# A change to a kernel

A Trainium2 kernel in Tile for eight cores. Each change is traced through the code before it is run; then its result is given, and at the end why.

## The inputs

From the reference program:

~~~python
kernel_name = 'mk_seq_preln_d1_jaxref_r4_06a885'
_drawn_inputs = setup_float32
def setup_float32(seed: int=0):
    np.random.seed(seed)
    _w = jnp.asarray
    def _L0_attn_setup():
        import jax, jax.numpy as jnp
        import numpy as np
        D_MODEL = 256
        H = 4
        DK = 128
        DV = 64
        EPS = 1e-05
        SCALE = DK ** (-0.5)
        def _delta_rule(q, k, v, beta):
            b = q.shape[0]
            qt = jnp.moveaxis(q, 1, 0)
            kt = jnp.moveaxis(k, 1, 0)
            vt = jnp.moveaxis(v, 1, 0)
            bt = jnp.moveaxis(beta, 1, 0)
            S0 = jnp.zeros((b, H, DK, DV), q.dtype)
            def step(S, inp):
                q_t, k_t, v_t, b_t = inp
                pred = jnp.einsum('bhk,bhkv->bhv', k_t, S)
                delta = (v_t - pred) * b_t[..., None]
                S = S + k_t[..., :, None] * delta[..., None, :]
                o_t = jnp.einsum('bhk,bhkv->bhv', q_t, S)
                return (S, o_t)
            _, o = jax.lax.scan(step, S0, (qt, kt, vt, bt))
            return jnp.moveaxis(o, 0, 1)
        key = jax.random.key(0)
        ks = jax.random.split(key, 8)
        w = lambda k, i, o: jax.random.normal(k, (i, o), jnp.float32) * 2.0 ** (-2.5) * (6.0 / (i + o)) ** 0.5 * 2
        return {'x': jax.random.normal(ks[0], (2, 1024, D_MODEL), jnp.float32), 'Wq': w(ks[1], D_MODEL, H * DK), 'Wk': w(ks[2], D_MODEL, H * DK), 'Wv': w(ks[3], D_MODEL, H * DV), 'Wb': w(ks[4], D_MODEL, H), 'Wg': w(ks[5], D_MODEL, H * DV), 'Wo': w(ks[6], H * DV, D_MODEL), 'norm_w': jnp.ones((DV,), jnp.float32)}
    _L0_attn_in = _L0_attn_setup()
    def _L0_ffn_setup():
        import jax, jax.numpy as jnp
        import numpy as np
        B, S, D, E, K = (4, 512, 256, 8, 2)
        H = 4 * D
        key = jax.random.key(0)
        k0, k1, k2, k3 = jax.random.split(key, 4)
        x = jax.random.normal(k0, (B, S, D), dtype=jnp.float32)
        router_w = jax.random.normal(k1, (E, D), dtype=jnp.float32) * 0.02
        w1 = jax.random.normal(k2, (E, H, D), dtype=jnp.float32) * 0.02
        w2 = jax.random.normal(k3, (E, D, H), dtype=jnp.float32) * 0.02
        return {'x': x, 'router_w': router_w, 'w1': w1, 'w2': w2}
    _L0_ffn_in = _L0_ffn_setup()
    _d = {'L0_attn_x': _L0_attn_in['x'], 'L0_attn_Wq': _L0_attn_in['Wq'], 'L0_attn_Wk': _L0_attn_in['Wk'], 'L0_attn_Wv': _L0_attn_in['Wv'], 'L0_attn_Wb': _L0_attn_in['Wb'], 'L0_attn_Wg': _L0_attn_in['Wg'], 'L0_attn_Wo': _L0_attn_in['Wo'], 'L0_attn_norm_w': _L0_attn_in['norm_w'], 'L0_ffn_router_w': _L0_ffn_in['router_w'], 'L0_ffn_w1': _L0_ffn_in['w1'], 'L0_ffn_w2': _L0_ffn_in['w2']}
    _x0 = _d['L0_attn_x']
    _d['L0_attn_x'] = jax.random.normal(jax.random.fold_in(jax.random.key(0), 1), (8, 512, 256), dtype=_x0.dtype)
    del _x0
    return _d
def setup_float32(seed=0):
    import zlib
    import numpy as np
    out = dict(_drawn_inputs(seed))
    spreads = {'L0_attn_norm_w': (1.0, 0.2)}
    factors = {}
    for name, (base, spread) in spreads.items():
        noise = np.random.default_rng([zlib.crc32(name.encode()), seed]).standard_normal(out[name].shape)
        drawn = base * np.exp(spread * noise) if base else spread * noise
        out[name] = jnp.asarray(drawn.astype(out[name].dtype))
    for name, factor in factors.items():
        out[name] = (out[name] * factor).astype(out[name].dtype)
    return out
def setup_inputs():
    return {k: jnp.asarray(v).astype(jnp.bfloat16) for k, v in setup_float32(0).items()}
~~~

## The kernel

This version passes the check below.

~~~python
import numpy as np
import concourse.bass as bass
import concourse.tile as tile
from concourse import mybir
from concourse.kernels.custom_comms.operand import DstId, remote_transfer
from concourse.libnrt import PhysicalAddress, get_dma_mask_from_physical, logical_to_physical_core_id
BF = mybir.dt.bfloat16
F32 = mybir.dt.float32
F16 = mybir.dt.float16
U16 = mybir.dt.uint16
U32 = mybir.dt.uint32
I32 = mybir.dt.int32
ACT = mybir.ActivationFunctionType
OP = mybir.AluOpType
AX = mybir.AxisListType
H, DK, DV, E, CAP = 4, 128, 64, 8, 96
NCH = 4
NS = E * CAP // 128
NHF = 2
NXI = 4
NARM = 256
NEX = 3
S0 = NEX * CAP // 128
def input_shard_spec():
    return {"L0_attn_x": (("core_a", "core_b", "hbm"), None, None)}
class Sched:
    def __init__(self, banks):
        self.free = {}
        self.done = {}
        self.banks = [(0.0, b) for b in banks]
        self.ready = []
        self.parked = {}
        self.seq = 0
        self.now = 0.0
    def add(self, gen, prio=0.0, t=0.0, lag=0.0):
        self.ready.append([t, prio, self.seq, gen, None, 0, lag])
        self.seq += 1
    def sig(self, key, extra=0.0):
        self.done[key] = self.now + extra
    def give(self, bank):
        self.banks.append((self.now, bank))
        self.cur[5] = 0
    def start(self, g):
        t, req = g[0], g[4]
        if req is None:
            return t, None
        kind = req[0]
        if kind == "wait":
            for k in req[1]:
                if k not in self.done:
                    return None, None
                t = max(t, self.done[k])
            return t, None
        if kind in ("bank", "PEB"):
            if len(self.banks) <= (2 if g[1] >= 1 else 0):
                return None, None
            b = min(self.banks)
            t = max(t, b[0])
            return (t if kind == "bank" else max(t, self.free.get("PE", 0.0))), b
        if kind == "any":
            best = None
            for e, d in req[1].items():
                s = max(t, self.free.get(e, 0.0))
                if best is None or s + d < best[0]:
                    best = (s + d, s, e, d)
            return best[1], best
        return max(t, self.free.get(kind, 0.0)), None
    def run(self):
        while self.ready:
            best = None
            for g in self.ready:
                s, x = self.start(g)
                if s is None:
                    continue
                key = (max(s, g[0] + (min(g[1], 0.0) if g[5] else g[1])) + g[6], g[1], g[2])
                if best is None or key < best[0]:
                    best = (key, g, s, x)
            assert best is not None, "stuck"
            _, g, s, x = best
            req, send = g[4], None
            if req is not None:
                if req[0] in ("bank", "PEB"):
                    self.banks.remove(x)
                    send = x[1]
                    g[0] = s
                    if req[0] == "PEB":
                        g[5] = 1
                        self.free["PE"] = s + req[1]
                        g[0] = s + req[1] + (0.2 if len(req) < 3 else req[2])
                elif req[0] == "wait":
                    g[0] = s
                else:
                    e, d = (x[2], x[3]) if req[0] == "any" else (req[0], req[1])
                    self.free[e] = s + d
                    g[0] = s + d + (0.2 if len(req) < 3 else req[2])
                    send = e
            self.now = g[0]
            self.cur = g
            try:
                g[4] = g[3].send(send)
            except StopIteration:
                self.ready.remove(g)
def _consts():
    import ml_dtypes
    r = np.arange(128)
    bf = lambda a: np.asarray(a, np.float32).astype(ml_dtypes.bfloat16).view(np.uint16)
    cols = [np.eye(128)]
    f = [np.broadcast_to(np.arange(16), (128, 16)), r[:, None] + 128 * np.arange(4)[None, :],
         np.broadcast_to(CAP * np.arange(1, E + 1), (128, E)), np.full((128, 1), 1e-5), np.full((128, 1), 1e-12),
         np.full((128, 1), -0.5), np.full((128, 1), np.e)]
    f32 = np.ascontiguousarray(np.concatenate(f, 1).astype(np.float32)).view(np.uint16)
    first = np.ascontiguousarray(np.concatenate([bf(np.eye(128)), f32], 1))
    cols = [(r[None, :] >= r[:, None]), (r[None, :] > r[:, None]), np.ones((128, 128))]
    for s in (1, 2, 4, 8, 16, 32, 64):
        blk = r // s
        ev = r[(blk % 2) == 0]
        cols.append(blk[:, None] == (ev // s)[None, :] + 1)
    od = r[(r % 2) == 1]
    cols.append(r[:, None] == od[None, :] - 1)
    cols.append(np.broadcast_to(CAP * np.arange(E) / 128, (128, E)))
    tok = np.broadcast_to(np.arange(512), (128, 512)).astype(np.float16).view(np.uint16)
    second = np.ascontiguousarray(np.concatenate([bf(np.concatenate(cols, 1)), tok], 1))
    return first, second
def kernel(tc, ins, outs):
    nc = tc.nc
    x, out = ins["L0_attn_x"], outs[0]
    can, cbn = _consts()
    cad = nc.inline_tensor(can, name="catab")
    cbd = nc.inline_tensor(cbn, name="cbtab")
    with tc.manual_schedule(), tc.tile_pool(name="cst", bufs=1) as cst, tc.tile_pool(name="big", bufs=1) as big, \
            tc.tile_pool(name="wk", bufs=4) as wk, tc.tile_pool(name="dr", bufs=1, space=bass.MemoryType.DRAM) as dr, \
            tc.tile_pool(name="ps", bufs=1, space=bass.MemoryType.PSUM) as ps:
        xt = big.tile([128, NCH, 256], BF, name="xt")
        xr = x[0].rearrange("(c p) d -> p c d", p=128)
        ca = cst.tile([128, can.shape[1]], U16, name="ca")
        c16 = cst.tile([128, cbn.shape[1]], U16, name="c16")
        wkt = big.tile([128, 2, 512], BF, name="wkt")
        wqt = big.tile([128, 2, 512], BF, name="wqt")
        wvg = big.tile([128, 2, 512], BF, name="wvg")
        wbt = big.tile([128, 2, 4], BF, name="wbt")
        wot = big.tile([128, 2, 256], BF, name="wot")
        rwt = big.tile([8, 256], BF, name="rwt")
        nwt = big.tile([128, 1], BF, name="nwt")
        kp = lambda w: w[:, :].rearrange("(k p) n -> p k n", p=128)
        nw2 = ins["L0_attn_norm_w"][:].rearrange("(p o) -> p o", o=1)
        nc.sync.dma_start(xt[:, 0], xr[:, 0])
        nc.scalar.dma_start(xt[:, 1:4], xr[:, 1:4])
        nc.sync.dma_start(ca[:], cad[:, :])
        nc.scalar.add_instruction(mybir.InstLoadActFuncSet(
            name=nc.get_next_instruction_name(), engine=mybir.EngineType.Activation, ins=[], outs=[], act_func_set_id=6))
        nc.sync.dma_start(wkt[:], kp(ins["L0_attn_Wk"]))
        nc.sync.dma_start(wbt[:], kp(ins["L0_attn_Wb"]))
        nc.sync.dma_start(c16[:], cbd[:, :])
        nc.sync.dma_start(wqt[:], kp(ins["L0_attn_Wq"]))
        nc.sync.dma_start(wvg[:, :, 0:256], kp(ins["L0_attn_Wv"]))
        nc.sync.dma_start(wvg[:, :, 256:512], kp(ins["L0_attn_Wg"]))
        nc.sync.dma_start(wot[:], kp(ins["L0_attn_Wo"]))
        nc.sync.dma_start(rwt[:], ins["L0_ffn_router_w"][:, :])
        nc.sync.dma_start(nwt[0:64], nw2)
        nc.sync.dma_start(nwt[64:128], nw2)
        w1T = [big.tile([128, 2, 1024], BF, name=f"w1T{e}") for e in range(E)]
        w2T = [big.tile([128, 8, 256], BF, name=f"w2T{e}") for e in range(E)]
        for e in range(E):
            nc.sync.dma_start_transpose(w1T[e][:], ins["L0_ffn_w1"][e])
            nc.sync.dma_start_transpose(w2T[e][:], ins["L0_ffn_w2"][e])
        ident = ca[:, 0:128].bitcast(BF)
        cf = ca[:, 128:].bitcast(F32)
        iota8, iotah, tokc, capn, eps5, eps12 = cf[:, 0:8], cf[:, 0:NS], cf[:, 16:20], cf[:, 20:28], cf[:, 28:29], cf[:, 29:30]
        mhalf, econ = cf[:, 30:31], cf[:, 31:32]
        cb = c16[:].bitcast(BF)
        causal, triu, ones = (cb[:, i * 128:(i + 1) * 128] for i in range(3))
        maskc = {s: c16[:, 384 + 64 * i:448 + 64 * i] for i, s in enumerate((1, 2, 4, 8, 16, 32, 64))}
        mask1t = c16[:, 832:896]
        capb = cb[:, 896:904]
        iotat = c16[:, 904:1416].bitcast(F16)
        iota16 = iotat[:, 0:128]
        x1 = big.tile([128, NCH, 256], F32, name="x1")
        xd = [dr.tile([256, 256], BF, name=f"xd{i}") for i in range(2)]
        tki = [big.tile([128, NS], U32, name=f"tki{i}") for i in range(2)]
        sw = [big.tile([128, 2, NS], F32, name=f"sw{i}") for i in range(2)]
        x2T = big.tile([128, 2, 512], BF, name="x2T")
        oh = big.tile([128, NCH, 2, 8], BF, name="oh")
        fl = big.tile([128, NCH, 8], F32, name="fl")
        e8 = big.tile([128, NCH, 8], F32, name="e8")
        Z = big.tile([128, NCH], F32, name="Z")
        xhi = big.tile([128, NCH, 256], BF, name="xhi")
        mine = xhi
        xlo = big.tile([128, NCH, 256], BF, name="xlo")
        x2n = [big.tile([128, 256], BF, name=f"x2n{c}") for c in range(NCH)]
        Ag = big.tile([128, 2, NEX, CAP], BF, name="Ag")
        yT = [big.tile([128, 2, NS * 128], BF, name=f"yT{i}") for i in range(2)]
        every = big.tile([128, 7, NCH, 256], BF, name="every")
        xgT = [big.tile([128, 2, NS * 128], BF, name=f"xgT{i}") for i in range(2)]
        wv = big.tile([128, NCH, 2], F32, name="wv")
        cnt = big.tile([128, 1], I32, name="cnt")
        cnf = big.tile([128, 2], F32, name="cnf")
        xg = [[big.tile([128, 256], BF, name=f"xg{i}_{s}") if s >= (0 if i else S0) else None for s in range(NS)] for i in range(2)]
        sc = Sched([f"P{i}" for i in range(8)])
        BANK = ("bank",)
        W = lambda *k: ("wait", k)
        ANY = lambda a, v: ("any", {"ACT": a, "DVE": v})
        def pst(b, shape, name, dt=F32):
            return ps.tile(shape, dt, tag=b, bufs=1, name=name)
        def wt(shape, dt, name, bufs=4):
            return wk.tile(shape, dt, tag=name, bufs=bufs, name=name)
        def copy(e, dst, src):
            (nc.scalar.copy if e == "ACT" else nc.vector.tensor_copy)(dst, src)
        def ln(src, dst, tag, pool=False):
            st, mv, l = wt([128, 6], F32, tag + "st"), wt([128, 2], F32, tag + "mv"), wt([128, 1], F32, tag + "l")
            yield "DVE", .34
            nc.vector.bn_stats(st[:], src)
            yield "DVE", .07
            nc.vector.bn_aggr(mv[:], st[:])
            if pool:
                yield "POOL", .75
                nc.gpsimd.tensor_scalar(l[:], mv[:, 1:2], 1.0, 1e-5, OP.mult, OP.add)
                nc.gpsimd.tensor_tensor(l[:], l[:], mhalf, OP.pow)
            else:
                yield "ACT", .14
                nc.scalar.activation(l[:], mv[:, 1:2], ACT.Ln, bias=eps5)
                yield "ACT", .14
                nc.scalar.activation(l[:], l[:], ACT.Exp, scale=-0.5)
            yield "DVE", .3
            nc.vector.tensor_scalar(dst, src, mv[:, 0:1], l[:], OP.subtract, OP.mult)
        at_cm = tc.tile_pool(name="at", bufs=1)
        at = at_cm.__enter__()
        xnT = at.tile([128, 2, 512], BF, name="xnT")
        qT = at.tile([128, H, 512], BF, name="qT")
        kn = at.tile([128, NCH, 512], BF, name="kn")
        vt = at.tile([128, NCH, 256], BF, name="vt")
        gate = at.tile([128, NCH, 256], BF, name="gate")
        per = lambda n, k=NCH: [at.tile([128, H, 128], BF, name=f"{n}{c}") for c in range(k)]
        kT, Pm, Nt, WT, Dm, DT = (per(n) for n in ("kT", "Pm", "Nt", "WT", "D", "DT"))
        LV = (2, 4, 8, 16, 32, 64)
        XI = {(s, g): at.tile([128, 2, H, 128], BF, tag=f"L{g}{i}", name=f"XI{s}_{g}") for g in range(2) for i, s in enumerate(LV)}
        rwT = at.tile([128, 2, 8], BF, name="rwT")
        l1 = at.tile([128, NCH, H], F32, name="l1")
        sv = at.tile([128, NCH, H], F32, name="sv")
        sk = at.tile([128, NCH, H], F32, name="sk")
        ss = at.tile([128, NCH, H], F32, name="ss")
        oss = at.tile([128, NCH, H], F32, name="oss")
        idb = ident.unsqueeze(1).to_broadcast([128, H, 128])
        def g_pool():
            yield W("ca")
            for g in range(2):
                for c in (2 * g, 2 * g + 1):
                    yield "POOL", .55
                    nc.gpsimd.tensor_copy(Dm[c][:], idb)
                    yield "POOL", .55
                    nc.gpsimd.tensor_copy(DT[c][:], idb)
                    sc.sig(("D", c))
                for s in LV:
                    for b in range(2):
                        yield "POOL", .55
                        nc.gpsimd.tensor_copy(XI[s, g][:, b], idb)
                        sc.sig(("XI", s, 2 * g + b))
            for k in range(2):
                yield "POOL", .9
                nc.gpsimd.tensor_scalar(wot[:, k], wot[:, k], nwt[:], None, OP.mult)
            sc.sig("wo")
        def g_ln(c):
            yield W(f"x{c}")
            xn = wt([128, 256], BF, "xn")
            yield from ln(xt[:, c], xn[:], "a")
            b = yield "PEB", .21
            pt = pst(b, [128, 2, 128], "pt", BF)
            for k in range(2):
                nc.tensor.transpose(pt[:, k], xn[:, k * 128:k * 128 + 128], ident)
            yield "DVE", .2
            nc.vector.tensor_copy(xnT[:, :, c * 128:c * 128 + 128], pt[:])
            sc.give(b)
            sc.sig(("xnT", c))
        def g_beta():
            yield W("wb", *[("xnT", c) for c in range(NCH)])
            b = yield "PEB", .2
            psB = pst(b, [128, NCH, H], "psB")
            for c in range(NCH):
                for k in range(2):
                    nc.tensor.matmul(psB[:, c], xnT[:, k, c * 128:c * 128 + 128], wbt[:, k], start=k == 0, stop=k == 1)
            yield "DVE", .08
            nc.vector.tensor_scalar(l1[:], psB[:], -1.0, 44.0, OP.mult, OP.min)
            sc.give(b)
            yield "ACT", .14
            nc.scalar.activation(l1[:], l1[:], ACT.Exp)
            yield "ACT", .14
            nc.scalar.activation(l1[:], l1[:], ACT.Ln, bias=1.0)
            sc.sig("l1")
            yield "ACT", .14
            nc.scalar.activation(sv[:], l1[:], ACT.Exp, scale=-0.5)
            sc.sig("sv")
        def halves(ap, s, odd):
            return ap.rearrange("p h (b two s) -> p h b two s", two=2, s=s)[:, :, :, odd, :]
        def halves2(ap, s, odd):
            return ap.rearrange("p (b two s) -> p b two s", two=2, s=s)[:, :, odd, :]
        def mk(m, s):
            return m.rearrange("p (b s) -> p b s", s=s).unsqueeze(1).to_broadcast([128, H, 64 // s, s])
        def cmp_(ap, s):
            return ap.rearrange("p h (b s) -> p h b s", s=s)
        def g_k(c):
            cs = slice(c * 128, c * 128 + 128)
            yield W("wk", ("xnT", c))
            b = yield "PEB", .85
            pk = pst(b, [128, H, 128], "pk")
            for k in range(2):
                nc.tensor.matmul(pk[:].rearrange("p h d -> p (h d)"), xnT[:, k, cs], wkt[:, k], start=k == 0, stop=k == 1)
            sq = wt([128, 128], BF, "sq", 1)
            yield "ACT", 1.0
            for h in range(H):
                nc.scalar.activation(sq[:], pk[:, h], ACT.Square, accum_out=ss[:, c, h:h + 1])
            yield "ACT", .14
            nc.scalar.activation(sk[:, c], ss[:, c], ACT.Ln, bias=eps12)
            yield W("l1")
            yield "DVE", .07
            nc.vector.tensor_add(sk[:, c], sk[:, c], l1[:, c])
            yield "ACT", .14
            nc.scalar.activation(sk[:, c], sk[:, c], ACT.Exp, scale=-0.5)
            e = yield ANY(1.0, .6)
            if e == "ACT":
                for h in range(H):
                    nc.scalar.mul(kn[:, c, h * 128:h * 128 + 128], pk[:, h], sk[:, c, h:h + 1])
            else:
                nc.vector.tensor_tensor(kn[:, c].rearrange("p (h d) -> p h d", h=H), pk[:],
                                        sk[:, c].unsqueeze(2).to_broadcast([128, H, 128]), OP.mult)
            sc.give(b)
            b = yield "PEB", .43
            pt = pst(b, [128, H, 128], "pkt", BF)
            for h in range(H):
                nc.tensor.transpose(pt[:, h], kn[:, c, h * 128:h * 128 + 128], ident)
            yield "DVE", .33
            nc.vector.tensor_copy(kT[c][:], pt[:])
            sc.give(b)
            sc.sig(("kT", c))
            b = yield "PEB", .43
            pg = pst(b, [128, H, 128], "pg")
            for h in range(H):
                nc.tensor.matmul(pg[:, h], kT[c][:, h], kT[c][:, h])
            yield "ACT", .48
            nc.scalar.mul(Nt[c][:], pg[:], -1.0)
            sc.give(b)
            yield W(("D", c), "cb")
            yield "DVE", .34, 0.0
            nc.vector.copy_predicated(halves(Dm[c][:], 1, 0), mk(maskc[1], 1), halves(Nt[c][:], 1, 0))
            yield "DVE", .34
            nc.vector.copy_predicated(halves(DT[c][:], 1, 1), mk(mask1t, 1), halves(Nt[c][:], 1, 1))
            for s in LV:
                xi = XI[s, c // 2][:, c % 2]
                b = yield "PEB", .21
                px = pst(b, [128, H, 64], "px")
                for h in range(H):
                    nc.tensor.matmul(px[:, h], Nt[c][:, h], halves2(Dm[c][:, h], s, 0))
                yield W(("XI", s, c))
                yield "DVE", .34
                nc.vector.copy_predicated(halves(xi, s, 0), mk(maskc[s], s), cmp_(px[:], s))
                sc.give(b)
                b = yield "PEB", (.42 if s != 64 else .21)
                pd = pst(b, [128, 2, H, 64], "pd")
                if s != 64:
                    for h in range(H):
                        nc.tensor.matmul(pd[:, 0, h], DT[c][:, h], halves2(xi[:, h], s, 0))
                for h in range(H):
                    nc.tensor.matmul(pd[:, 1, h], xi[:, h], halves2(DT[c][:, h], s, 1))
                if s != 64:
                    e = yield "any", {"ACT": .26, "DVE": .33}
                    copy(e, halves(Dm[c][:], s, 0), cmp_(pd[:, 0], s))
                    t0 = sc.now
                e = yield ANY(.26, .33)
                copy(e, halves(DT[c][:], s, 1), cmp_(pd[:, 1], s))
                sc.give(b)
            sc.sig(("T", c))
            if c:
                b = yield "PEB", .43
                pw = pst(b, [128, H, 128], "pw")
                for h in range(H):
                    nc.tensor.matmul(pw[:, h], kn[:, c, h * 128:h * 128 + 128], DT[c][:, h])
                yield "ACT", .48
                nc.scalar.mul(WT[c][:], pw[:], -1.0)
                sc.give(b)
                sc.sig(("WT", c))
        def g_v(c):
            cs = slice(c * 128, c * 128 + 128)
            yield W("wv", "sv", ("xnT", c))
            b = yield "PEB", .85
            pv = pst(b, [128, 512], "pv")
            for k in range(2):
                nc.tensor.matmul(pv[:], xnT[:, k, cs], wvg[:, k], start=k == 0, stop=k == 1)
            yield "DVE", .34
            nc.vector.tensor_tensor(vt[:, c].rearrange("p (h d) -> p h d", h=H), pv[:, 0:256].rearrange("p (h d) -> p h d", h=H),
                                    sv[:, c].unsqueeze(2).to_broadcast([128, H, 64]), OP.mult)
            sc.sig(("vt", c))
            eg = wt([128, 256], F32, "eg")
            yield "ACT", .26
            nc.scalar.activation(eg[:], pv[:, 256:512], ACT.Exp, scale=-1.0)
            yield "POOL", .81
            nc.gpsimd.tensor_scalar(eg[:], eg[:], 1e19, None, OP.min)
            yield "ACT", .31
            nc.scalar.activation(eg[:], eg[:], ACT.Ln, bias=1.0)
            sg = wt([128, 256], BF, "sg")
            yield "ACT", .31
            nc.scalar.activation(sg[:], eg[:], ACT.Exp, scale=-1.0)
            yield "DVE", .34
            nc.vector.tensor_tensor(gate[:, c], pv[:, 256:512], sg[:], OP.mult)
            sc.give(b)
            sc.sig(("gate", c))
        def g_q(h):
            yield W("wq", *[("xnT", c) for c in range(NCH)])
            b = yield "PEB", .85
            pq = pst(b, [128, 512], "pq")
            for k in range(2):
                nc.tensor.matmul(pq[:], wqt[:, k, h * 128:h * 128 + 128], xnT[:, k], start=k == 0, stop=k == 1)
            e = yield ANY(.48, .6)
            if e == "ACT":
                nc.scalar.mul(qT[:, h], pq[:], DK ** -0.5)
            else:
                nc.vector.tensor_scalar(qT[:, h], pq[:], DK ** -0.5, None, OP.mult)
            sc.give(b)
            sc.sig(("q", h))
        def g_p(c):
            cs = slice(c * 128, c * 128 + 128)
            yield W(("kT", c), *[("q", h) for h in range(H)])
            b = yield "PEB", .43
            pp = pst(b, [128, H, 128], "pp")
            for h in range(H):
                nc.tensor.matmul(pp[:, h], kT[c][:, h], qT[:, h, cs])
            yield "DVE", .6
            nc.vector.tensor_tensor(Pm[c][:], pp[:], causal.unsqueeze(1).to_broadcast([128, H, 128]), OP.mult)
            sc.give(b)
            sc.sig(("P", c))
        def g_rw():
            yield W("rw")
            b = yield "PEB", .1
            pr = pst(b, [128, 2, 8], "prw", BF)
            for k in range(2):
                nc.tensor.transpose(pr[:, k], rwt[:, k * 128:k * 128 + 128], ident[0:8, 0:8])
            yield "DVE", .07
            nc.vector.tensor_copy(rwT[:], pr[:])
            sc.give(b)
            sc.sig("rwT")
        st = {}
        def g_chain():
            Sb = None
            acc = None
            for c in range(NCH):
                cs = slice(c * 128, c * 128 + 128)
                yield W(("T", c), ("vt", c))
                if c == 0:
                    bs = st["bs"] = yield BANK
                b = yield BANK
                st["po", c] = b, pst(b, [128, 2, H, 64], "ch")
                ch = st["po", c][1]
                yield "PE", .21
                for h in range(H):
                    nc.tensor.matmul(ch[:, 0, h], DT[c][:, h], vt[:, c, h * 64:h * 64 + 64], start=h == 0, stop=c == 0, skip_group_check=True)
                if c:
                    yield W(("WT", c), "Sb")
                    yield "PE", .21
                    for h in range(H):
                        nc.tensor.matmul(ch[:, 0, h], WT[c][:, h], Sb[:, h], start=False, stop=True, skip_group_check=True)
                dl = wt([128, H, 64], BF, "dl")
                yield "ACT", .26
                nc.scalar.copy(dl[:], ch[:, 0])
                if acc is None:
                    acc = st["S"] = pst(bs, [128, 512], "pS")
                    pS = acc[:, 0:256].rearrange("p (h d) -> p h d", h=H)
                Sp = Sb
                if c < NCH - 1:
                    yield "PE", .21
                    for h in range(H):
                        nc.tensor.matmul(pS[:, h], kn[:, c, h * 128:h * 128 + 128], dl[:, h], start=c == 0 and h == 0, stop=c == NCH - 2,
                                         skip_group_check=True)
                    Sb = wt([128, H, 64], BF, "Sb")
                    yield "DVE", .33
                    nc.vector.tensor_copy(Sb[:], pS)
                    sc.sig("Sb")
                    if c == NCH - 2:
                        sc.give(bs)
                yield W(("P", c))
                yield "PE", .42
                if c:
                    for h in range(H):
                        nc.tensor.matmul(ch[:, 1, h], qT[:, h, cs], Sp[:, h], start=False, stop=False, skip_group_check=True)
                for h in range(H):
                    nc.tensor.matmul(ch[:, 1, h], Pm[c][:, h], dl[:, h], start=False, stop=True, skip_group_check=True)
                sc.sig(("po", c))
        def g_post(c):
            cs = slice(c * 128, c * 128 + 128)
            yield W(("po", c), ("gate", c), "wo", "rwT")
            b, ch = st["po", c]
            po = ch[:, 1]
            osq = wt([128, 64], BF, "osq", 1)
            yield "ACT", .79
            for h in range(H):
                nc.scalar.activation(osq[:], po[:, h], ACT.Square, accum_out=oss[:, c, h:h + 1])
            if c < 2:
                yield "ACT", .14
                nc.scalar.activation(oss[:, c], oss[:, c], ACT.Ln, scale=1.0 / DV, bias=eps5)
                yield "ACT", .14
                nc.scalar.activation(oss[:, c], oss[:, c], ACT.Exp, scale=-0.5)
            else:
                yield "POOL", .8
                nc.gpsimd.tensor_scalar(oss[:, c], oss[:, c], 1.0 / DV, 1e-5, OP.mult, OP.add)
                nc.gpsimd.tensor_tensor(oss[:, c], oss[:, c], mhalf.to_broadcast([128, H]), OP.pow)
            og = wt([128, H * 64], BF, "og")
            if c != 1:
                yield "POOL", .7
                gv = gate[:, c].rearrange("p (h d) -> p h d", h=H)
                nc.gpsimd.tensor_tensor(gv, gv, oss[:, c].unsqueeze(2).to_broadcast([128, H, 64]), OP.mult)
                yield "DVE", .34
                nc.vector.tensor_tensor(og[:].rearrange("p (h d) -> p h d", h=H), po, gv, OP.mult)
            else:
                yield "DVE", .78
                for h in range(H):
                    hs = slice(h * 64, h * 64 + 64)
                    nc.vector.scalar_tensor_tensor(og[:, hs], po[:, h], oss[:, c, h:h + 1], gate[:, c, hs], OP.mult, OP.mult)
            sc.give(b)
            b = yield "PEB", .21
            pt = pst(b, [128, 2, 128], "pot", BF)
            for k in range(2):
                nc.tensor.transpose(pt[:, k], og[:, k * 128:k * 128 + 128], ident)
            ogT = wt([128, 2, 128], BF, "ogT")
            e = yield ANY(.26, .2)
            copy(e, ogT[:], pt[:])
            sc.give(b)
            b = yield "PEB", .6
            pa = pst(b, [128, 256], "pa")
            nc.tensor.matmul(pa[:], ident, xt[:, c], start=True, stop=False)
            for k in range(2):
                nc.tensor.matmul(pa[:], ogT[:, k], wot[:, k], start=False, stop=k == 1)
            xn = x2n[c]
            yield from ln(pa[:], xn[:], "f", c >= 2)
            st["pa", c] = b, pa
            sc.sig(("pa", c))
            nc.sync.dma_start(xd[c // 2][c % 2 * 128:c % 2 * 128 + 128, :], xn[:])
            b = yield "PEB", .21
            pt = pst(b, [128, 2, 128], "pxt", BF)
            for k in range(2):
                nc.tensor.transpose(pt[:, k], xn[:, k * 128:k * 128 + 128], ident)
            e = yield ANY(.26, .2)
            copy(e, x2T[:, :, cs], pt[:])
            sc.give(b)
            b = yield "PEB", .05
            pl = pst(b, [128, 8], "pl")
            for k in range(2):
                nc.tensor.matmul(pl[:, 0:8], x2T[:, k, cs], rwT[:, k], start=k == 0, stop=k == 1)
            mx, ix = wt([128, 8], F32, "mx"), wt([128, 8], U16, "ix")
            yield "DVE", .08
            nc.vector.max(mx[:], pl[:, 0:8])
            yield "DVE", .08
            nc.vector.max_index(ix[:], mx[:], pl[:, 0:8])
            sc.give(b)
            yield "DVE", .09, 0.0
            nc.vector.tensor_tensor(oh[:, c], ix[:, 0:2].unsqueeze(2).to_broadcast([128, 2, 8]),
                                    iota8.unsqueeze(1).to_broadcast([128, 2, 8]), OP.is_equal)
            sc.sig(("oh", c), .2)
            if c < 2:
                nm = wt([128, 1], F32, "nm")
                yield "DVE", .07
                nc.vector.tensor_scalar(nm[:], mx[:, 0:1], -1.0, None, OP.mult)
                yield "ACT", .3
                nc.scalar.activation(e8[:, c], mx[:], ACT.Exp, bias=nm[:], accum_out=Z[:, c:c + 1])
            else:
                yield "DVE", .08
                nc.vector.tensor_scalar(e8[:, c], mx[:], mx[:, 0:1], None, OP.subtract)
                yield "POOL", .6
                nc.gpsimd.tensor_tensor(e8[:, c], econ.to_broadcast([128, 8]), e8[:, c], OP.pow)
                yield "DVE", .08
                nc.vector.tensor_reduce(Z[:, c:c + 1], e8[:, c], AX.X, OP.add)
            sc.sig(("e8", c))
        def g_hilo(c):
            yield W(("pa", c))
            b, pa = st["pa", c]
            yield "ACT", .26
            nc.scalar.copy(x1[:, c], pa[:])
            sc.give(b)
            yield "POOL", .35
            nc.gpsimd.tensor_copy(xhi[:, c], x1[:, c])
            yield "POOL", .62
            nc.gpsimd.tensor_tensor(xlo[:, c], x1[:, c], xhi[:, c], OP.subtract)
            sc.sig(("hilo", c))
        def g_sw():
            yield W(("e8", 0), ("e8", 1), *[("gate", c) for c in range(NCH)], *[("kT", c) for c in range(NCH)])
            yield "ACT", 1.3
            nc.scalar.add_instruction(mybir.InstLoadActFuncSet(
                name=nc.get_next_instruction_name(), engine=mybir.EngineType.Activation, ins=[], outs=[], act_func_set_id=10))
            sc.sig("gelu")
        def g_route(hf):
            c0, c1 = 2 * hf, 2 * hf + 2
            n = 2
            cr = slice(c0, c1)
            yield W(*[("oh", c) for c in range(c0, c1)])
            b = yield "PEB", .3
            pR = pst(b, [128, n + 1, 8], "pR")
            for c in range(n):
                m = 2 * (c + 1)
                for i in range(m):
                    nc.tensor.matmul(pR[:, c], ones if i < 2 * c else triu, oh[:, c0 + i // 2, i % 2], start=i == 0, stop=False)
                nc.tensor.matmul(pR[:, c], ones, capb, start=False, stop=True)
            for i in range(2 * n):
                nc.tensor.matmul(pR[:, n], ones, oh[:, c0 + i // 2, i % 2], start=i == 0, stop=i == 2 * n - 1)
            pr = pR[:, 0:n]
            if hf == 0:
                sel = wt([128, n, NEX], F32, "sel", 1)
                yield "DVE", .08, 0.0
                nc.vector.tensor_add(sel[:], oh[:, cr, 0, 0:NEX], oh[:, cr, 1, 0:NEX])
                yield "DVE", .08
                nc.vector.scalar_tensor_tensor(sel[:], pr[:, :, 0:NEX], 1.0, sel[:], OP.add, OP.mult)
                for c in range(n):
                    for e in range(NEX):
                        yield "DVE", .13, 0.0
                        nc.vector.tensor_scalar(Ag[:, c, e], iotat[:, e * CAP + 1:e * CAP + CAP + 1], sel[:, c, e:e + 1], None, OP.is_equal)
                    sc.sig(("A", c), .2)
            yield "DVE", .08
            nc.vector.tensor_tensor(fl[:, cr], pr, capn.unsqueeze(1).to_broadcast([128, n, 8]), OP.is_ge)
            rb = wt([128, n, 8], F32, "rb", 2)
            yield "DVE", .08
            nc.vector.scalar_tensor_tensor(rb[:], fl[:, cr], 8192.0, pr, OP.mult, OP.add)
            yield "DVE", .08, 0.0
            nc.vector.tensor_reduce(cnf[:, hf:hf + 1], pR[:, n], AX.X, OP.max)
            sc.give(b)
            tmp, slot = wt([128, n, 2, 8], F32, "tmp", 2), wt([128, n, 2], F32, "slot", 2)
            hi, lo = wt([128, n, 2], I32, "hi", 2), wt([128, n, 2], F32, "lo", 2)
            yield "DVE", .1
            nc.vector.tensor_tensor(tmp[:], oh[:, cr], rb[:].unsqueeze(2).to_broadcast([128, n, 2, 8]), OP.mult)
            yield "DVE", .1
            nc.vector.tensor_reduce(slot[:], tmp[:], AX.X, OP.add)
            yield "DVE", .08
            nc.vector.tensor_scalar(hi[:], slot[:], 1.0 / 128, -0.498046875, OP.mult, OP.add)
            yield "DVE", .08
            nc.vector.scalar_tensor_tensor(lo[:], hi[:], -128.0, slot[:], OP.mult, OP.add)
            Lo, Hi, HV = wt([128, n, 2, 128], F16, "Lo", 2), wt([128, n, 2, NS], F32, "Hi", 2), wt([128, n, 2, 2, NS], F16, "HV", 2)
            yield "DVE", .1, 0.0
            nc.vector.tensor_tensor(Hi[:], hi[:].unsqueeze(3).to_broadcast([128, n, 2, NS]),
                                    iotah.unsqueeze(1).unsqueeze(1).to_broadcast([128, n, 2, NS]), OP.is_equal)
            for j in range(n):
                for k in range(2):
                    e = yield "any", ({"DVE": .17, "POOL": .45} if hf == 0 else {"POOL": .45}), 0.0
                    (nc.vector if e == "DVE" else nc.gpsimd).tensor_scalar(Lo[:, j, k], iota16, lo[:, j, k:k + 1], None, OP.is_equal)
            yield W(*[("e8", c) for c in range(c0, c1)])
            yield "DVE", .3, 0.0
            nc.vector.reciprocal(Z[:, cr], Z[:, cr])
            nc.vector.tensor_tensor(HV[:, :, :, 0], Hi[:], tokc[:, 0:2].unsqueeze(2).unsqueeze(2).to_broadcast([128, n, 2, NS]), OP.mult)
            nc.vector.tensor_tensor(wv[:, cr], e8[:, cr, 0:2], Z[:, cr].unsqueeze(2).to_broadcast([128, n, 2]), OP.mult)
            yield "DVE", .12
            nc.vector.tensor_tensor(HV[:, :, :, 1], Hi[:], wv[:, cr].unsqueeze(3).to_broadcast([128, n, 2, NS]), OP.mult)
            b = yield "PEB", .15
            pI = pst(b, [128, 2, NS], "pI")
            for j in range(n):
                for k in range(2):
                    nc.tensor.matmul(pI[:].rearrange("p a s -> p (a s)"), Lo[:, j, k], HV[:, j, k].rearrange("p a s -> p (a s)"),
                                     start=j + k == 0, stop=j == n - 1 and k == 1)
            yield "DVE", .08, 0.0
            nc.vector.tensor_copy(tki[hf][:], pI[:, 0])
            sc.sig(("tki", hf), .2)
            for s in range(0 if hf else S0, NS):
                nc.gpsimd.indirect_dma_start(xg[hf][s][:], None, xd[hf][:, :], bass.IndirectOffsetOnAxis(ap=tki[hf][:, s:s + 1], axis=0))
            yield "DVE", .08
            nc.vector.tensor_copy(sw[hf][:], pI[:])
            sc.sig(("sw", hf))
            sc.give(b)
            if hf:
                yield "DVE", .08
                nc.vector.tensor_reduce(cnt[:], cnf[:], AX.X, OP.max)
                sc.sig("cnt")
        def g_load():
            yield W("cnt", ("y", 0, E - 1))
            yield "ACT", .4
            yield "DVE", .4
            yield "PE", .4
            st["worst"] = nc.values_load(cnt[0:1, 0:1], engines=[mybir.EngineType.PE, mybir.EngineType.Activation, mybir.EngineType.DVE],
                                         min_val=0, max_val=512)
        def g_mg():
            bs, xp = [], []
            yield W(("A", 1))
            for e in range(0, NEX, 2):
                bs.append((yield BANK))
            for c in range(2):
                yield W(("A", c))
                for e in range(NEX):
                    yield "PE", .15, (0.0 if c == 0 else .2)
                    if e % 2 == 0 and len(xp) <= e // 2:
                        xp.append(pst(bs[e // 2], [128, 2, 2, CAP], f"xp{e}"))
                    for k in range(2):
                        nc.tensor.matmul(xp[e // 2][:, e % 2, k], x2n[c][:, k * 128:k * 128 + 128], Ag[:, c, e], start=c + e % 2 + k == 0, stop=c == 1,
                                         skip_group_check=True)
                    if c:
                        sc.sig(("xp", e))
            for e in range(NEX):
                yield W(("xp", e))
                eng = yield "any", {"ACT": .26, "DVE": .27}, 0.0
                copy(eng, xgT[0][:, :, e * CAP:e * CAP + CAP], xp[e // 2][:, e % 2])
                if e % 2 or e == NEX - 1:
                    sc.give(bs[e // 2])
                sc.sig(("xe", e), .2)
        for k, t in (("x0", 2.5), ("x1", 2.9), ("x2", 2.9), ("x3", 2.9), ("ca", 3.1), ("wk", 4.8), ("wb", 4.9), ("cb", 6.0), ("wq", 6.6), ("wv", 7.4), ("rw", 9.0)):
            sc.done[k] = t
        sc.add(g_pool())
        for c in range(NCH):
            sc.add(g_ln(c), -1 + .1 * c)
        sc.add(g_beta(), -.2)
        for c in range(NCH):
            sc.add(g_k(c), .01 * c, lag=.7 if c > 1 else 0.0)
        for c in range(NCH):
            sc.add(g_v(c), 1.5 + .3 * c, lag=.9 if c > 1 else .3)
        for h in range(H):
            sc.add(g_q(h), 2.0, lag=.4)
        for c in range(NCH):
            sc.add(g_p(c), 2.5 + .3 * c, lag=.9 if c > 1 else .4)
        sc.add(g_rw(), 1.0)
        sc.add(g_chain(), -.5)
        for c in range(NCH):
            sc.add(g_post(c), -.4 + .1 * c if c < 2 else .1, lag=.1 if c > 1 else 0.0)
            sc.add(g_hilo(c), .3)
        sc.add(g_sw(), .1)
        sc.add(g_route(0), -.2)
        sc.add(g_route(1), 0)
        sc.add(g_mg(), -.3)
        sc.add(g_load(), .8)
        if True:
            Pts = {}
            pO = {}
            def g_gather(hf, s):
                yield W(("tki", hf))
                yield "POOL", .96, 2.2
                b = yield "PEB", .13
                pt = pst(b, [128, 2, 128], "pxg", BF)
                for k in range(2):
                    nc.tensor.transpose(pt[:, k], xg[hf][s][:, k * 128:k * 128 + 128], ident)
                e = yield ANY(.26, .2)
                f = 0 if hf else max(0, NEX * CAP - s * 128)
                copy(e, xgT[hf][:, :, s * 128 + f:s * 128 + 128], pt[:, :, f:128])
                sc.give(b)
                sc.sig(("xg", hf, s))
            def g_pt(hf):
                yield W(("sw", hf))
                for s in range(NS):
                    yield "DVE", .2, 0.0
                    if s % 4 == 0:
                        Pts[hf, s // 4] = at.tile([128, 4, 256], BF, tag=f"L{hf}{3 + s // 4}", name=f"Pt{hf}{s // 4}")
                    nc.vector.tensor_scalar(Pts[hf, s // 4][:, s % 4], iotat[:, 0:256], sw[hf][:, 0, s:s + 1], sw[hf][:, 1, s:s + 1], OP.is_equal, OP.mult)
                    sc.sig(("Pt", hf, s), .2)
            def g_exp(hf, e):
                es = slice(e * CAP, e * CAP + CAP)
                yield W(*([("xe", e)] if hf == 0 and e < NEX else [("xg", hf, s) for s in range(e * CAP // 128, -(-(e + 1) * CAP // 128))]))
                hT = at.tile([128, 8, CAP], BF, tag=f"L0{e % 3}", name="hT")
                for g in ((0, 1, 2, 3), (4, 5, 6, 7)):
                    b = yield "PEB", .208, 0.0
                    ph = pst(b, [128, 4, CAP], "ph")
                    for j, ht in enumerate(g):
                        if j == 2:
                            yield "PE", .208, 0.0
                        for k in range(2):
                            nc.tensor.matmul(ph[:, j], w1T[e][:, k, ht * 128:ht * 128 + 128], xgT[hf][:, k, es], start=k == 0, stop=k == 1)
                    sc.add(g_gelu(hf, e, g, b, ph, hT), 0, sc.now + .2)
                yield W(*[("h", hf, e, g) for g in (0, 4)])
                b = yield "PEB", .415, 0.0
                py = pst(b, [128, 2, CAP], "py")
                for d in range(2):
                    if d:
                        yield "PE", .415
                    for ht in range(8):
                        nc.tensor.matmul(py[:, d], w2T[e][:, ht, d * 128:d * 128 + 128], hT[:, ht], start=ht == 0, stop=ht == 7)
                yield "DVE", .27
                nc.vector.tensor_copy(yT[hf][:, :, es], py[:])
                sc.give(b)
                sc.sig(("y", hf, e))
            def g_gelu(hf, e, g, b, ph, hT):
                yield W("gelu")
                yield "ACT", .4
                nc.scalar.activation(hT[:, g[0]:g[-1] + 1], ph[:, 0:len(g)], ACT.Gelu)
                sc.give(b)
                sc.sig(("h", hf, e, g[0]))
            def g_seed(hf):
                yield W(("hilo", 2 * hf), ("hilo", 2 * hf + 1), ("y", hf, 0))
                b = yield BANK
                yield "PE", .53, 0.0
                pO[hf] = pst(b, [128, 2, 256], f"pO{hf}")
                for c in range(2):
                    nc.tensor.matmul(pO[hf][:, c], ident, xhi[:, 2 * hf + c], start=c == 0, stop=False, skip_group_check=True)
                    nc.tensor.matmul(pO[hf][:, c], ident, xlo[:, 2 * hf + c], start=False, stop=False, skip_group_check=True)
                sc.sig(("seed", hf))
            def g_tr(hf, s):
                yield W(*[("y", hf, e) for e in range(s * 128 // CAP, min(E, -(-(s + 1) * 128 // CAP)))])
                b = yield "PEB", .13
                pt = pst(b, [128, 2, 128], "pyt", BF)
                for k in range(2):
                    nc.tensor.transpose(pt[:, k], yT[hf][:, k, s * 128:s * 128 + 128], ident)
                ys = wk.tile([128, 256], BF, tag="ys", name="ys")
                st["ys", hf, s] = ys
                e = yield ANY(.26, .2)
                copy(e, ys[:], pt[:].rearrange("p k d -> p (k d)"))
                sc.give(b)
                sc.sig(("ys", hf, s))
            def g_comb(hf):
                yield W(("seed", hf))
                for s in range(NS):
                    yield W(("Pt", hf, s), ("ys", hf, s))
                    yield "PE", .27, (0.2 if s == NS - 1 else 0.0)
                    for c in range(2):
                        nc.tensor.matmul(pO[hf][:, c], Pts[hf, s // 4][:, s % 4, c * 128:c * 128 + 128], st["ys", hf, s][:], start=False, stop=s == NS - 1, skip_group_check=True)
                sc.sig(("fin", hf))
            for hf in range(2):
                sc.add(g_pt(hf), 2.0)
                for s in range(0 if hf else S0, NS):
                    sc.add(g_gather(hf, s), .01 * s)
                for e in range(E):
                    sc.add(g_exp(hf, e), .3 + .05 * e, lag=.2)
                sc.add(g_seed(hf), .5, lag=.2)
                for q in range(NS):
                    sc.add(g_tr(hf, q), -.1)
                sc.add(g_comb(hf), -.05)
            sc.run()
            with tc.If(st["worst"] > CAP):
                wo = big.tile([128, NCH, 2, 8], F32, name="wo")
                wov = big.tile([128, NCH, 8], F32, name="wov")
                hds = [at.tile([128, 2, 512], BF, tag=t, name=f"hd{t}") for t in ("L10", "L11", "L12", "L15")]
                hd = [hds[i // 2][:, i % 2] for i in range(8)]
                nc.vector.tensor_tensor(wo[:], oh[:], wv[:].unsqueeze(3).to_broadcast([128, NCH, 2, 8]), OP.mult)
                nc.vector.tensor_add(wov[:], wo[:, :, 0], wo[:, :, 1])
                nc.vector.tensor_mul(wov[:], wov[:], fl[:])
                rest = sorted(b for _, b in sc.banks)
                phs = [pst(b, [128, 512], f"phd{i}") for i, b in enumerate(rest[0:2])]
                pyt = [pst(b, [128, 256], f"pyd{i}") for i, b in enumerate(rest[2:6])]
                acc = lambda c: pO[c // 2][:, c % 2]
                sA, sB, sC, sD, sE = (tc.alloc_semaphore(f"ovf{i}") for i in range(5))
                with tc.tile_critical(name="overflow", done={(sE, NCH): [*pO.values(), x1, x2T, wov, *hds, *w1T, *w2T, *phs, *pyt]}):
                    for c in range(NCH):
                        nc.vector.tensor_copy(x1[:, c], acc(c)).then_inc(sD, 1)
                    for e in range(E):
                        for ht in range(8):
                            i = e * 8 + ht
                            if i >= 2:
                                nc.tensor.wait_ge(sB, i - 1)
                            for k in range(2):
                                m = nc.tensor.matmul(phs[i % 2][:], w1T[e][:, k, ht * 128:ht * 128 + 128], x2T[:, k], start=k == 0, stop=k == 1)
                            m.then_inc(sA, 1)
                            nc.scalar.wait_ge(sA, i + 1)
                            if e and ht == 0:
                                nc.scalar.wait_ge(sC, 4 * e)
                            nc.scalar.activation(hd[ht], phs[i % 2][:], ACT.Gelu).then_inc(sB, 1)
                        nc.tensor.wait_ge(sB, 8 * e + 8)
                        for c in range(NCH):
                            i = e * NCH + c
                            if e:
                                nc.tensor.wait_ge(sD, i + 1)
                            for ht in range(8):
                                m = nc.tensor.matmul(pyt[c][:], hd[ht][:, c * 128:c * 128 + 128], w2T[e][:, ht], start=ht == 0, stop=ht == 7, skip_group_check=True)
                            m.then_inc(sC, 1)
                            nc.vector.wait_ge(sC, i + 1)
                            nc.vector.wait_ge(sD, i + 1)
                            nc.vector.scalar_tensor_tensor(x1[:, c], pyt[c][:], wov[:, c, e:e + 1], x1[:, c], OP.mult, OP.add).then_inc(sD, 1)
                    nc.vector.wait_ge(sD, NCH * E + NCH)
                    for c in range(NCH):
                        nc.vector.tensor_copy(acc(c), x1[:, c]).then_inc(sE, 1)
            for c in range(NCH):
                copy("DVE" if c % 2 else "ACT", mine[:, c], pO[c // 2][:, c % 2])
            dst = out.rearrange("r (c p) d -> c p r d", p=128)
            with tc.collective(replica_groups=[list(range(8))], shared_outs=[every[:]], sems=NCH) as cc:
                for arm in tc.SwitchCoreId([mybir.EngineType.Pool, mybir.EngineType.SP, mybir.EngineType.Activation], n=NARM):
                    rank = arm.logical % 8
                    phys = [logical_to_physical_core_id(arm.logical - rank + r, arm.node_id_4, trn_type="TRN2") for r in range(8)]
                    mask = [get_dma_mask_from_physical(p, phys[0]) for p in phys]
                    to = PhysicalAddress.from_phys(phys[0])
                    if not rank:
                        cc.wait_entry_barrier(synchronizes=[])
                    for c in range(NCH):
                        if rank:
                            cc.remote_dma_fused([remote_transfer(
                                dst_ids=[DstId(rid=to.rid, pnc=to.pnc)], dma_engine_mask=mask[rank], remote_sem=cc.sems[c].sem,
                                src=mine[:, c], dst=every[:, rank - 1, c])])
                        else:
                            cc.wait_inc(cc.sems[c], sum(bin(m).count("1") for m in mask[1:]), acquire=[every[:, :, c]])
                            if c == 0:
                                nc.scalar.dma_start(out[0].rearrange("(c p) d -> p c d", p=128), mine[:])
                            nc.sync.dma_start(dst[c, :, 1:4], every[:, 0:3, c])
                            nc.scalar.dma_start(dst[c, :, 4:8], every[:, 3:7, c])
            at_cm.__exit__(None, None, None)
~~~

## The check

Each version is built for the chip and then run in the instruction-level simulator with its race detector on. The run must end, and the outputs must be finite and agree with the reference within bounds. A version can fail by a data race, a semaphore race, a deadlock, NaN or inf, wrong values, a read of memory that it has not written, or a refusal by the build. The simulator fills memory that was never written with NaN and refuses most reads of bytes that still belong to an earlier tile. Tile gives a tile its slot at its first write; tiles of one tag take their slots in the order in which the code first writes them, while other ready work may be reordered; a deadlock over slots is found when the kernel is built.

## Change 1, to the kernel above

~~~diff
--- before.py
+++ after.py
@@ -740,7 +740,12 @@
             def g_exp(hf, e):
                 es = slice(e * CAP, e * CAP + CAP)
                 yield W(*([("xe", e)] if hf == 0 and e < NEX else [("xg", hf, s) for s in range(e * CAP // 128, -(-(e + 1) * CAP // 128))]))
-                hT = at.tile([128, 8, CAP], BF, tag=f"L0{e % 3}", name="hT")
+                i = hf * E + e
+                if i:
+                    yield W(("ph", i - 1))
+                if i > 2:
+                    yield W(("py", i - 3))
+                hT = at.tile([128, 8, CAP], BF, tag=f"L0{i % 3}", name="hT")
                 for g in ((0, 1, 2, 3), (4, 5, 6, 7)):
                     b = yield "PEB", .208, 0.0
                     ph = pst(b, [128, 4, CAP], "ph")
@@ -750,6 +755,7 @@
                         for k in range(2):
                             nc.tensor.matmul(ph[:, j], w1T[e][:, k, ht * 128:ht * 128 + 128], xgT[hf][:, k, es], start=k == 0, stop=k == 1)
                     sc.add(g_gelu(hf, e, g, b, ph, hT), 0, sc.now + .2)
+                sc.sig(("ph", i))
                 yield W(*[("h", hf, e, g) for g in (0, 4)])
                 b = yield "PEB", .415, 0.0
                 py = pst(b, [128, 2, CAP], "py")
@@ -758,6 +764,7 @@
                         yield "PE", .415
                     for ht in range(8):
                         nc.tensor.matmul(py[:, d], w2T[e][:, ht, d * 128:d * 128 + 128], hT[:, ht], start=ht == 0, stop=ht == 7)
+                sc.sig(("py", i))
                 yield "DVE", .27
                 nc.vector.tensor_copy(yT[hf][:, :, es], py[:])
                 sc.give(b)
@@ -802,7 +809,7 @@
                 for s in range(0 if hf else S0, NS):
                     sc.add(g_gather(hf, s), .01 * s)
                 for e in range(E):
-                    sc.add(g_exp(hf, e), .3 + .05 * e, lag=.2)
+                    sc.add(g_exp(hf, e), .3 + .05 * e, lag=1.1)
                 sc.add(g_seed(hf), .5, lag=.2)
                 for q in range(NS):
                     sc.add(g_tr(hf, q), -.1)
~~~

### Trace

1. Hunk by hunk.
   - Hunk 1 adds `i = hf * E + e`, a wait on `("ph", i - 1)` for `i` above 0 and a wait on `("py", i - 3)` for `i` above 2. The tag of `hT` changes from `L0{e % 3}` to `L0{i % 3}` in pool `at`.
   - Hunk 2 signals `("ph", i)` after both groups' up-projection matmuls are emitted.
   - Hunk 3 signals `("py", i)` after the down-projection matmuls, before the copy into `yT`.
   - Hunk 4 raises the lag of `g_exp` from .2 to 1.1. No hardware semaphore, shape or operand changes.

2. Names. `W(("ph", i - 1))` gives `("wait", (("ph", i-1),))`, which `start` looks up in `done`. `sig` stores the same tuple form. No other generator signals "ph" or "py"; the tuples nearby are "po", "pa", "y" and "h". `i` is local to each generator, so the sixteen do not overwrite each other.

3. Do the new waits form a cycle that ends in "stuck"?
   - Trip i=0 waits only for `("xe", 0)`.
   - Trip i=3 (hf 0, e 3) waits for the gather of s=2 (288//128=2 up to 3), then ph 2 and py 0. py 0 needs `("h", 0, 0, 0)` and `("h", 0, 0, 4)`, which need "gelu" and ACT.
   - Trip i=8 (hf 1, e 0) waits for gathers of slot 0, then ph 7 and py 5.
   - Trip i=15 waits for ph 14 and py 12.
   Every edge points to a smaller `i`. The outside inputs (`tki`, `xe`, "gelu") come from `g_route`, `g_mg` and `g_sw`, none of which waits for an expert. `g_load` waits for `("y", 0, 7)`, and nothing waits for `g_load`. The graph has no cycle.

4. Can banks run out? Each expert holds two `ph` banks until its `g_gelu`, and one for `py`. The py wait admits at most three experts before "gelu" is signalled, so six banks. `g_sw` needs `gate` and `kT`, and `g_v` at priority 1.5 or more asks for more than two free banks. Could the experts hold six while a late `g_v` starves? In the old code experts 0 to 2 could hold the same six, since expert 3 needs gathers; the new order holds no more, and lag 1.1 makes them claim later. The `xe` signals follow routing of chunks 0 and 1, while `g_v` becomes ready around 8 in the model's time. The exact clock is not summed here; a small residue stays.

5. Slots of `hT`. Tags run 0,1,2,0,1,2,0,1 for hf 0, then i=8 takes L02, i=9 L00, and i=15 L00. Is the first-write order consistent? The first write of tile i is in `g_gelu`. Tile i+3 is created only after `sc.sig(("py", i))`, hence after both gelus and all sixteen down matmuls of expert i are emitted. So every reader of the old tile precedes the new tile in code, and Tile supplies the cross-engine wait at release. The boundary i=8 follows i=5 on L02, again py 5.

6. Other tenants of those tags. `XI[2,0]`, `XI[4,0]` and `XI[8,0]` use L00 to L02, and their last reads are in `g_k(0)` and `g_k(1)`, before `("T", 0)` and `("T", 1)`, on which the chain and so all routing rest. `Pt` uses L03, L04, L13, L14; `hds` use L10, L11, L12, L15. None meets `i % 3`. The size is 1536 bytes against 2048 for XI, so no growth.

7. Could the lag upset the four-slot "ys" tag? A fifth `ys` emitted before `g_comb` reads the first would wait for a later matmul. Experts now emit `y` in rising order, so `g_tr` produces s=0,1,2 in turn. `g_seed` needs `("y", hf, 0)`, at .5 plus .2, ahead of an expert at 1.1 or more. `g_comb` at -.05 follows soon. `Pt` at 2.0 depends on `sw`, ready well before. Delaying experts gives the combine more room, not less.

8. PSUM and tail. `py` is given back after its `yT` copy as before; the earlier "py" signal releases only `hT`, which that copy does not read. At the end six banks are free beside the two `pO`, as `rest[0:6]` needs. The overflow path and collective read nothing renamed.

9. Weighing. Nothing found is certain to fail; the residue is a schedule-dependent stall over banks or `ys`. The riskiest new access is the gelu write into the reused L0 slot at i=8, closed by `yield W(("py", i - 3))`. The forecast is a pass.

Verdict before the run: it passes the check (chance of passing: 90 in 100).

### Result

The version passed the check.

## Why change 1 passed

A near version deadlocked:

~~~text
concourse.bass_interp.DeadlockException: Deadlock detected!
Tile hT_1740 (needed by I-1791, InstActivation from kernel.py::768) is waiting for a slot of tag 'L01' of pool 'at' (bufs=1); all of that tag's slots are held by hT_1075.
If the tiles on a line above must be live at the same time, raise bufs= for their tag or give some of them another tag.
Core 0, ins I-1801, InstActivation from kernel.py::768 deadlocked waiting for instruction I-1791, InstActivation from kernel.py::768 to start in instruction I-1801
Core 0, ins I-1821, InstMatmult from kernel.py::760 deadlocked waiting for instruction I-1791, InstActivation from kernel.py::768 to complete in instruction I-1821
[cut]
~~~

From that version to this one:

~~~diff
--- before.py
+++ after.py
@@ -741,5 +741,10 @@
                 es = slice(e * CAP, e * CAP + CAP)
                 yield W(*([("xe", e)] if hf == 0 and e < NEX else [("xg", hf, s) for s in range(e * CAP // 128, -(-(e + 1) * CAP // 128))]))
-                hT = at.tile([128, 8, CAP], BF, tag=f"L0{e % 3}", name="hT")
+                i = hf * E + e
+                if i:
+                    yield W(("ph", i - 1))
+                if i > 2:
+                    yield W(("py", i - 3))
+                hT = at.tile([128, 8, CAP], BF, tag=f"L0{i % 3}", name="hT")
                 for g in ((0, 1, 2, 3), (4, 5, 6, 7)):
                     b = yield "PEB", .208, 0.0
@@ -751,4 +756,5 @@
                             nc.tensor.matmul(ph[:, j], w1T[e][:, k, ht * 128:ht * 128 + 128], xgT[hf][:, k, es], start=k == 0, stop=k == 1)
                     sc.add(g_gelu(hf, e, g, b, ph, hT), 0, sc.now + .2)
+                sc.sig(("ph", i))
                 yield W(*[("h", hf, e, g) for g in (0, 4)])
                 b = yield "PEB", .415, 0.0
@@ -759,4 +765,5 @@
                     for ht in range(8):
                         nc.tensor.matmul(py[:, d], w2T[e][:, ht, d * 128:d * 128 + 128], hT[:, ht], start=ht == 0, stop=ht == 7)
+                sc.sig(("py", i))
                 yield "DVE", .27
                 nc.vector.tensor_copy(yT[hf][:, :, es], py[:])
~~~

The easiest place to break was reuse of the three one-buffer tags `L00` to `L02` by sixteen `hT` tiles. Tile gives the slot at the first write, which is the `ACT.Gelu` in `g_gelu`, and frees it after the last down-projection read.

The printed diff from the near version leaves the lag alone, so that version is the kernel before the change with `lag=1.1`, still with `e % 3` and none of the new waits. Its message says an activation, I-1791, needed tag 'L01' for `hT_1740` while `hT_1075` held it. A second activation, I-1801, sat behind I-1791, and matmult I-1821 waited for I-1791 to complete. Likely the holder's remaining down matmuls stood behind that matmult on the PE queue; the message names neither those matmuls nor the two experts.

With `e % 3` the boundary is tight: hf 0 e=7 and hf 1 e=1 both use `L01`, only two experts apart. The earlier kernel had no line against this, only the order that `lag=.2` produced.

In this version `i % 3` with `yield W(("py", i - 3))` closes it. The signal follows all sixteen down matmuls of expert i-3, so the next holder's Gelu is emitted after every read of the old tile. `("ph", i - 1)` also keeps the experts' up-projections in order. The slot rule comes from the check's text and the message.

On a chip. No chip run of this version is shown, and a pass in the simulator leaves that open.

The trace in hindsight. Step 5 decided it: `py` of i-3 precedes the next tile on the tag.

Two reasons were false. Step 7: "Experts now emit `y` in rising order". No line orders the down projections of i, i+1 and i+2; only i-3 before i is forced. Step 4: "since expert 3 needs gathers". Expert 3 does need one, but `g_gather` waits for `tki`, not "gelu", so gathers did not cap the old code at six banks; the new py wait does.

Steps 4 and 9 left a bank stall and the four-slot `ys` order open, with the model times not summed; the pass settles both for this schedule. The trace did not see that `lag=1.1` without the waits deadlocks.

To carry over. Under `tc.manual_schedule()`, when a change delays generators that share one-buffer tags, check that each tile's first write is emitted after the last read of that tag's previous tile, across the boundary between halves too, better by a wait than by priorities.
